# A change to a kernel

A Trainium2 kernel in Tile. Each change is traced through the code before it is run; then its result is given, and at the end why.

## The inputs

The reference program's inputs, by name, type and shape:

~~~text
x: float32 [16, 128, 1024]
ctx_4096: float32 [16, 128, 1024]
g_xattn: float32 [1]
g_ffn: float32 [1]
L0_xattn_Wq: float32 [1024, 1024]
L0_xattn_Wk: float32 [1024, 256]
L0_xattn_Wv: float32 [1024, 256]
L0_xattn_Wo: float32 [1024, 1024]
L0_ffn_W_gate: float32 [2752, 1024]
L0_ffn_W_up: float32 [2752, 1024]
L0_ffn_W_down: float32 [1024, 2752]
~~~

## The kernel

This version passes the check below.

~~~python
import math
from contextlib import ExitStack
import concourse.bass as bass
import concourse.tile as tile
from concourse import bass_isa, mybir
from concourse._compat import with_exitstack
from concourse.bass import ts
from concourse.masks import make_identity
F32 = mybir.dt.float32
F32R = mybir.dt.float32r
AF = mybir.ActivationFunctionType
ALU = mybir.AluOpType
PSUM = bass.MemoryType.PSUM
DRAM = bass.MemoryType.DRAM
P = 128
NTOK = 2048
D = 1024
KT = D // P
FF = 2752
NFT = 22
HALF = FF - 21 * P
KV = 8
G = 4
HD = 32
TB = 512
NBLK = NTOK // TB
BPB = TB // P
EPS = 1e-5
SCALE = 1.0 / math.sqrt(HD)
CHUNKS = (range(0, 8), range(8, 16), range(16, 22))
@with_exitstack
def flamingo_kernel(ctx: ExitStack, tc: tile.TileContext, x, ctxt, gx, gf, wqkv, wo, wgu, wd, out):
    nc = tc.nc
    def pool(name, side=None, space=None):
        kw = {"name": name, "bufs": 1}
        if side:
            kw["side"] = side
        if space:
            kw["space"] = space
        return tc.tile_pool(**kw)
    cst = ctx.enter_context(pool("cst", "left"))
    dr = ctx.enter_context(pool("dr", None, DRAM))
    psA = ctx.enter_context(pool("psA", None, PSUM))
    ap = ctx.enter_context(pool("ap", "left"))
    ident = cst.tile([P, P], F32, name="ident")
    make_identity(nc, ident)
    mhalf = cst.tile([P, 1], F32, name="mhalf")
    nc.gpsimd.memset(mhalf, -0.5)
    ones = cst.tile([P, KV], F32, name="ones")
    nc.gpsimd.memset(ones, 1.0)
    zeros = cst.tile([P, KV], F32, name="zeros")
    nc.gpsimd.memset(zeros, 0.0)
    gate = cst.tile([P, 2], F32, name="gate")
    nc.sync.dma_start(gate[:, 0:1], gx.partition_broadcast(P))
    nc.sync.dma_start(gate[:, 1:2], gf.partition_broadcast(P))
    tg = cst.tile([P, 2], F32, name="tg")
    nc.scalar.activation(tg, gate, AF.Tanh)
    qhd, qld, khd, kld, vd, x1d, xhd, xld = ([None] * NBLK for _ in range(8))
    for t in range(NBLK):
        qhd[t] = dr.tile([D, TB], F32, name=f"qhd{t}")
        qld[t] = dr.tile([D, TB], F32, name=f"qld{t}")
        khd[t] = dr.tile([KV * HD, TB], F32, name=f"khd{t}")
        kld[t] = dr.tile([KV * HD, TB], F32, name=f"kld{t}")
        vd[t] = dr.tile([TB, KV * 66], F32, name=f"vd{t}")
        x1d[t] = dr.tile([TB, D], F32, name=f"x1d{t}")
        xhd[t] = dr.tile([P, KT, TB], F32, name=f"xhd{t}")
        xld[t] = dr.tile([P, KT, TB], F32, name=f"xld{t}")
    def f32(a):
        return a.bitcast(F32)
    def split(h, l, src):
        nc.scalar.copy(h, src)
        nc.vector.tensor_tensor(l, src, f32(h), ALU.subtract)
    def mm3(ps, lh, ll, rh, rl, first, last):
        nc.tensor.matmul(ps, lh, rh, start=first, stop=False)
        nc.tensor.matmul(ps, lh, rl, start=False, stop=False)
        nc.tensor.matmul(ps, ll, rh, start=False, stop=last)
    def layernorm(sp, xt, xn):
        st = sp.tile([P, 2, 6], F32, name="bst", tag="bst", bufs=2)
        for i in range(2):
            nc.vector.bn_stats(st[:, i, :], xt[:, ts(i, 512)])
        mv = sp.tile([P, 2], F32, name="mv", tag="mv", bufs=2)
        nc.vector.bn_aggr(mv, st)
        ve = sp.tile([P, 1], F32, name="ve", tag="ve", bufs=2)
        nc.vector.tensor_scalar(ve, mv[:, 1:2], EPS, None, ALU.add)
        rs = sp.tile([P, 1], F32, name="rs", tag="rs", bufs=2)
        nc.gpsimd.tensor_tensor(rs, ve, mhalf, ALU.pow)
        nc.vector.tensor_scalar(xn, xt, mv[:, 0:1], rs, ALU.subtract, ALU.mult)
    def weight(sp, src, bufs=2, shape=(P, D)):
        raw = sp.tile([P, D], F32, name="wraw", tag="wraw", bufs=2)
        wh = sp.tile([P, D], F32R, name="wh", tag="wh", bufs=bufs)
        wl = sp.tile([P, D], F32R, name="wl", tag="wl", bufs=bufs)
        nc.sync.dma_start(raw, src)
        split(wh, wl, raw)
        return wh, wl
    def project(pp, t):
        ah = pp.tile([P, KT, TB], F32R, name="ah", tag="ah", bufs=2)
        al = pp.tile([P, KT, TB], F32R, name="al", tag="al", bufs=2)
        for k in range(KT):
            raw = pp.tile([P, TB], F32, name="craw", tag="craw", bufs=3)
            nc.sync.dma_start(raw, ctxt[ts(k, P), ts(t, TB)])
            split(ah[:, k, :], al[:, k, :], raw)
        for f in range(2):
            wh, wl = weight(pp, wqkv[8 + f])
            ps = psA.tile([P, TB], F32, name="mm", tag="mm", bufs=5)
            for k in range(KT):
                mm3(ps, wh[:, ts(k, P)], wl[:, ts(k, P)], ah[:, k, :], al[:, k, :], k == 0, k == KT - 1)
            eh = pp.tile([P, TB], F32R, name="eh", tag="eh", bufs=2)
            el = pp.tile([P, TB], F32R, name="el", tag="el", bufs=2)
            split(eh, el, ps)
            nc.sync.dma_start(khd[t][ts(f, P), :], f32(eh))
            nc.sync.dma_start(kld[t][ts(f, P), :], f32(el))
        wv = [weight(pp, wqkv[10 + i]) for i in range(2)]
        for b in range(BPB):
            ps = psA.tile([P, TB], F32, name="mm", tag="mm", bufs=5)
            for k in range(KT):
                wh, wl = wv[k // 4]
                s = ts(k % 4, 256)
                mm3(ps[:, :256], ah[:, k, ts(b, P)], al[:, k, ts(b, P)], wh[:, s], wl[:, s], k == 0, k == KT - 1)
            vt = pp.tile([P, KV, 66], F32R, name="vt", tag="vt", bufs=2)
            pv = ps[:, :256].rearrange("p (h d) -> p h d", d=HD)
            nc.scalar.copy(vt[:, :, 0:HD], pv)
            nc.vector.tensor_copy(vt[:, :, HD : HD + 1], ones.unsqueeze(2))
            nc.vector.tensor_copy(vt[:, :, 2 * HD + 1 :], zeros.unsqueeze(2))
            nc.vector.tensor_tensor(vt[:, :, HD + 1 : 2 * HD + 1], pv, f32(vt[:, :, 0:HD]), ALU.subtract)
            nc.sync.dma_start(vd[t][ts(b, P), :], f32(vt).rearrange("p h d -> p (h d)"))
        ah = pp.tile([P, KT, TB], F32R, name="ah", tag="ah", bufs=2)
        al = pp.tile([P, KT, TB], F32R, name="al", tag="al", bufs=2)
        for b in range(BPB):
            xt = pp.tile([P, D], F32, name="xt", tag="xt", bufs=2)
            nc.sync.dma_start(xt, x[ts(t * BPB + b, P), :])
            xn = pp.tile([P, D], F32, name="xn", tag="xn")
            layernorm(pp, xt, xn)
            for q in range(2):
                pt = psA.tile([P, 4, P], F32, name="tr", tag="tr", bufs=1)
                for i in range(4):
                    nc.tensor.transpose(pt[:, i, :], xn[:, ts(4 * q + i, P)], ident)
                s = (slice(None), slice(4 * q, 4 * q + 4), ts(b, P))
                split(ah[s], al[s], pt)
        for f in range(8):
            wh, wl = weight(pp, wqkv[f])
            ps = psA.tile([P, TB], F32, name="mm", tag="mm", bufs=5)
            for k in range(KT):
                mm3(ps, wh[:, ts(k, P)], wl[:, ts(k, P)], ah[:, k, :], al[:, k, :], k == 0, k == KT - 1)
            eh = pp.tile([P, TB], F32R, name="eh", tag="eh", bufs=2)
            el = pp.tile([P, TB], F32R, name="el", tag="el", bufs=2)
            split(eh, el, ps)
            nc.sync.dma_start(qhd[t][ts(f, P), :], f32(eh))
            nc.sync.dma_start(qld[t][ts(f, P), :], f32(el))
    def attend(wp, t):
        for b2 in range(BPB // 2):
            oh = ap.tile([P, KV, 2, P], F32R, name="oh", tag="oh")
            ol = ap.tile([P, KV, 2, P], F32R, name="ol", tag="ol")
            for bi in range(2):
                b = 2 * b2 + bi
                bt = ts(b, P)
                ks = ap.tile([96, KV, P], F32R, name="ks", tag="ks")
                kv_view = [a[t].rearrange("(h d) t -> d h t", d=HD)[:, :, bt] for a in (khd, kld)]
                nc.sync.dma_start(f32(ks[0:32]), kv_view[0])
                nc.sync.dma_start(f32(ks[32:64]), kv_view[1])
                nc.sync.dma_start(f32(ks[64:96]), kv_view[0])
                vt = ap.tile([P, KV, 66], F32R, name="vta", tag="vta", bufs=2)
                nc.sync.dma_start(f32(vt).rearrange("p h d -> p (h d)"), vd[t][bt, :])
                sums = ap.tile([P, 32], F32, name="sums", tag="sums")
                oraw = ap.tile([P, KV, P], F32, name="oraw", tag="oraw")
                for c in range(KV // 2):
                    qs = ap.tile([96, 2 * G, P], F32R, name="qs", tag="qs", bufs=2)
                    qv = [a[t].rearrange("(h d) t -> d h t", d=HD)[:, ts(c, 2 * G), bt] for a in (qhd, qld)]
                    nc.sync.dma_start(f32(qs[0:32]), qv[0])
                    nc.sync.dma_start(f32(qs[32:64]), qv[0])
                    nc.sync.dma_start(f32(qs[64:96]), qv[1])
                    dt_ = ap.tile([P, 2, TB], F32, name="dt", tag="dt", bufs=2)
                    for j in range(2):
                        ps = psA.tile([P, TB], F32, name="sc", tag="sc", bufs=1)
                        nc.tensor.matmul(ps, ks[:, 2 * c + j, :], qs[:, ts(j, G), :], start=True, stop=True)
                        ss = ap.tile([P, TB], F32, name="ss", tag="ss", bufs=2)
                        nc.scalar.copy(ss, ps)
                        mx = ap.tile([P, TB], F32, name="mx", tag="mx", bufs=2)
                        nc.gpsimd.partition_all_reduce(mx, ss, P, bass_isa.ReduceOp.max)
                        nc.vector.tensor_tensor(dt_[:, j, :], ss, mx, ALU.subtract)
                    nc.scalar.activation(dt_, dt_, AF.Exp, scale=SCALE)
                    ph = ap.tile([P, 2, TB], F32R, name="ph", tag="ph")
                    pl = ap.tile([P, 2, TB], F32R, name="pl", tag="pl")
                    split(ph, pl, dt_)
                    os_ = ap.tile([33, 2, TB], F32, name="os", tag="os", bufs=2)
                    for j in range(2):
                        po = psA.tile([P, TB], F32, name="av", tag="av", bufs=1)
                        h = 2 * c + j
                        nc.tensor.matmul(po[:33], vt[:, h, 0:33], ph[:, j, :], start=True, stop=False)
                        nc.tensor.matmul(po[:33], vt[:, h, 0:33], pl[:, j, :], start=False, stop=False)
                        nc.tensor.matmul(po[:33], vt[:, h, 33:66], ph[:, j, :], start=False, stop=True)
                        nc.scalar.copy(os_[:, j, :], po[:33])
                    for g in range(G):
                        nc.sync.dma_start(oraw[ts(g, HD), ts(c, 2), :], os_[0:32, :, ts(g, P)])
                    nc.sync.dma_start(sums[ts(c, 32), :], os_[32:33, :, :])
                rc = ap.tile([P, 32], F32, name="rc", tag="rc")
                nc.vector.reciprocal(rc, sums)
                rd = dr.tile([KV, G, P], F32, name="rd", tag="rd", bufs=2)
                nc.sync.dma_start(rd.rearrange("h g (a b) -> (h g a) b", b=32), rc)
                rr = ap.tile([P, KV, P], F32, name="rr", tag="rr")
                for g in range(G):
                    nc.sync.dma_start(rr[ts(g, HD)], rd[:, g, :].partition_broadcast(HD))
                nc.vector.tensor_tensor(oraw, oraw, rr, ALU.mult)
                split(oh[:, :, bi, :], ol[:, :, bi, :], oraw)
            x1 = [ap.tile([P, D], F32, name="x1", tag="x1", bufs=2) for _ in range(2)]
            for bi in range(2):
                nc.sync.dma_start(x1[bi], x[ts(t * BPB + 2 * b2 + bi, P), :])
            for dh in range(2):
                acc = [psA.tile([P, TB], F32, name="mm", tag="mm", bufs=5) for _ in range(2)]
                for u in range(4):
                    wh, wl = weight(wp, wo[2 * u : 2 * u + 2, :, ts(dh, TB)].rearrange("u p d -> p u d"), shape=(P, 2, TB))
                    for i in range(2):
                        kv = 2 * u + i
                        for bi in range(2):
                            mm3(acc[bi], oh[:, kv, bi, :], ol[:, kv, bi, :], wh[:, ts(i, TB)], wl[:, ts(i, TB)], kv == 0, kv == KV - 1)
                for bi in range(2):
                    s = x1[bi][:, ts(dh, TB)]
                    nc.vector.scalar_tensor_tensor(s, acc[bi], tg[:, 0:1], s, ALU.mult, ALU.add)
            for bi in range(2):
                b = 2 * b2 + bi
                nc.sync.dma_start(x1d[t][ts(b, P), :], x1[bi])
                xn = ap.tile([P, D], F32, name="xn2", tag="xn2")
                layernorm(ap, x1[bi], xn)
                for q in range(2):
                    pt = psA.tile([P, 4, P], F32, name="tr", tag="tr", bufs=1)
                    for i in range(4):
                        nc.tensor.transpose(pt[:, i, :], xn[:, ts(4 * q + i, P)], ident)
                    eh = ap.tile([P, 4, P], F32R, name="e2h", tag="e2h")
                    el = ap.tile([P, 4, P], F32R, name="e2l", tag="e2l")
                    split(eh, el, pt)
                    nc.sync.dma_start(xhd[t][:, ts(q, 4), ts(b, P)], f32(eh))
                    nc.sync.dma_start(xld[t][:, ts(q, 4), ts(b, P)], f32(el))
    def feed(fp, t):
        ah = fp.tile([P, KT, TB], F32R, name="fh", tag="fh")
        al = fp.tile([P, KT, TB], F32R, name="fl", tag="fl")
        for q in range(2):
            nc.sync.dma_start(f32(ah[:, ts(q, 4), :]), xhd[t][:, ts(q, 4), :])
            nc.sync.dma_start(f32(al[:, ts(q, 4), :]), xld[t][:, ts(q, 4), :])
        yr = fp.tile([P, BPB, D], F32, name="yr", tag="yr")
        nc.sync.dma_start(yr, x1d[t].rearrange("(b p) d -> p b d", p=P))
        def proj(unit):
            wh, wl = weight(fp, wgu[unit])
            ps = psA.tile([P, TB], F32, name="mm", tag="mm", bufs=5)
            for k in range(KT):
                mm3(ps, wh[:, ts(k, P)], wl[:, ts(k, P)], ah[:, k, :], al[:, k, :], k == 0, k == KT - 1)
            return ps
        for ci, chunk in enumerate(CHUNKS):
            hs = {}
            for f in chunk:
                n = P if f < 21 else HALF
                sg = fp.tile([P, TB], F32, name="sg", tag="sg", bufs=2)
                hh = fp.tile([P, TB], F32R, name="hh", tag="hh", bufs=9)
                hl = fp.tile([P, TB], F32R, name="hl", tag="hl", bufs=9)
                pg = proj(2 * f)
                nc.scalar.activation(sg[:n], pg[:n], AF.Silu)
                if f < 21:
                    pu = proj(2 * f + 1)
                    nc.vector.tensor_tensor(sg, pu, sg, ALU.mult)
                    split(hh, hl, sg)
                else:
                    up = fp.tile([P, TB], F32, name="up", tag="up")
                    nc.scalar.copy(up[:n], pg[n:])
                    nc.vector.tensor_tensor(sg[:n], up[:n], sg[:n], ALU.mult)
                    split(hh[:n], hl[:n], sg[:n])
                    nc.vector.tensor_copy(hh[n:], f32(hl[:n]))
                hs[f] = hh, hl
            fs = list(chunk)
            for dh in range(2):
                acc = [psA.tile([P, TB], F32, name="mm", tag="mm", bufs=5) for _ in range(BPB)]
                for u in range(0, len(fs), 2):
                    raw = fp.tile([P, D], F32, name="wraw", tag="wraw", bufs=2)
                    wh = fp.tile([P, D], F32R, name="wh", tag="wh", bufs=2)
                    wl = fp.tile([P, D], F32R, name="wl", tag="wl", bufs=2)
                    if fs[u + 1] < 21:
                        nc.sync.dma_start(
                            raw.rearrange("p (u d) -> p u d", u=2),
                            wd[ts(fs[u] // 2, 2 * P), ts(dh, TB)].rearrange("(u p) d -> p u d", p=P),
                        )
                    else:
                        nc.sync.dma_start(raw[:, :TB], wd[ts(fs[u], P), ts(dh, TB)])
                        for z in range(2):
                            nc.sync.dma_start(raw[ts(z, HALF), TB:], wd[21 * P :, ts(dh, TB)])
                    split(wh, wl, raw)
                    for i in range(2):
                        f = fs[u + i]
                        hh, hl = hs[f]
                        first, last = u + i == 0, u + i == len(fs) - 1
                        s = ts(i, TB)
                        for b in range(BPB):
                            if f < 21:
                                mm3(acc[b], hh[:, ts(b, P)], hl[:, ts(b, P)], wh[:, s], wl[:, s], first, last)
                            else:
                                nc.tensor.matmul(acc[b], hh[:, ts(b, P)], wh[:, s], start=first, stop=False)
                                nc.tensor.matmul(acc[b], hh[:HALF, ts(b, P)], wl[:HALF, s], start=False, stop=last)
                for b in range(BPB):
                    s = yr[:, b, ts(dh, TB)]
                    nc.vector.scalar_tensor_tensor(s, acc[b], tg[:, 1:2], s, ALU.mult, ALU.add)
                    if ci == len(CHUNKS) - 1:
                        nc.sync.dma_start(out[ts(t * BPB + b, P), ts(dh, TB)], s)
    with pool("pp", "right") as pp:
        project(pp, 0)
        attend(pp, 0)
        for t in range(1, NBLK):
            project(pp, t)
    with pool("fp", "right") as fp:
        for t in range(NBLK):
            if t + 1 < NBLK:
                attend(fp, t + 1)
            feed(fp, t)
def kernel(**inputs):
    import numpy as np
    import concourse.bacc as bacc
    from concourse.bass_utils import run_bass_kernel_spmd as run
    c = np.ascontiguousarray
    w = {k[3:]: np.asarray(v) for k, v in inputs.items() if k.startswith("L0_")}
    def units(a):
        return c(a.reshape(KT, P, -1, P).transpose(2, 1, 0, 3).reshape(-1, P, D))
    g, u = w["ffn_W_gate"].T, w["ffn_W_up"].T
    n = 21 * P
    gu = np.empty((43, P, D), np.float32)
    gu[0:42:2] = units(c(g[:, :n]))
    gu[1:42:2] = units(c(u[:, :n]))
    gu[42:] = units(np.concatenate([g[:, n:], u[:, n:]], axis=1))
    wv = w["xattn_Wv"].reshape(2, 4, P, 256).transpose(0, 2, 1, 3).reshape(2, P, D)
    arrays = {
        "in_x": c(np.asarray(inputs["x"]).reshape(NTOK, D)),
        "in_ctxt": c(np.asarray(inputs["ctx_4096"]).reshape(NTOK, D).T),
        "in_gx": c(np.asarray(inputs["g_xattn"]).reshape(1)),
        "in_gf": c(np.asarray(inputs["g_ffn"]).reshape(1)),
        "in_wqkv": np.concatenate([units(w["xattn_Wq"]), units(w["xattn_Wk"]), wv]),
        "in_wo": c(w["xattn_Wo"].reshape(KV, P, D)),
        "in_wgu": gu,
        "in_wd": c(w["ffn_W_down"].T),
    }
    nc = bacc.Bacc("TRN2", target_bir_lowering=False, num_devices=1)
    args = [nc.dram_tensor(k, a.shape, mybir.dt.from_np(a.dtype), kind="ExternalInput").ap() for k, a in arrays.items()]
    args.append(nc.dram_tensor("out_x", (NTOK, D), F32, kind="ExternalOutput").ap())
    with tile.TileContext(nc) as tc:
        flamingo_kernel(tc, *args)
    r = run(nc, [arrays], core_ids=[0])
    return r.results[0]["out_x"].reshape(16, P, D)
~~~

## The check

Each version is built for the chip and then run in the instruction-level simulator with its race detector on. The run must end, and the outputs must be finite and agree with the reference within bounds. A version can fail by a data race, a semaphore race, a deadlock, NaN or inf, wrong values, a read of memory that it has not written, or a refusal by the build. The simulator fills memory that was never written with NaN and refuses most reads of bytes that still belong to an earlier tile. Tile gives a tile its slot at its first write; tiles of one tag take their slots in the order in which the code first writes them, while other ready work may be reordered; a deadlock over slots is found when the kernel is built. The race detector takes semaphore waits and drains, with what follows from them, as order. Queue order serves between TensorE's matmuls and transposes, except in the row-tile case below; on another engine it does not order a compute instruction's write after an earlier compute instruction's read, whatever the distance. It also counts as data races, when nothing orders them, two engines on one PSUM bank and 32-partition quadrant, reads included; two matmuls from different row tiles of one tiling mode into one bank and quadrant; and two Pool instructions in which different Q7 cores both read or both write the same 16 partitions, the cores being counted from each operand's start partition. A wait on an engine's compute instruction covers its earlier compute instructions. Most reads of SBUF or PSUM bytes last written under another tensor's name are refused, padding included.

## Change 1, to the kernel above

~~~diff
--- before.py
+++ after.py
@@ -27,7 +27,7 @@
 BPB = TB // P
 EPS = 1e-5
 SCALE = 1.0 / math.sqrt(HD)
-CHUNKS = (range(0, 8), range(8, 16), range(16, 22))
+CHUNKS = (range(0, 6), range(6, 12), range(12, 18), range(18, 22))
 @with_exitstack
 def flamingo_kernel(ctx: ExitStack, tc: tile.TileContext, x, ctxt, gx, gf, wqkv, wo, wgu, wd, out):
     nc = tc.nc
@@ -85,11 +85,11 @@
         rs = sp.tile([P, 1], F32, name="rs", tag="rs", bufs=2)
         nc.gpsimd.tensor_tensor(rs, ve, mhalf, ALU.pow)
         nc.vector.tensor_scalar(xn, xt, mv[:, 0:1], rs, ALU.subtract, ALU.mult)
-    def weight(sp, src, bufs=2, shape=(P, D)):
-        raw = sp.tile([P, D], F32, name="wraw", tag="wraw", bufs=2)
-        wh = sp.tile([P, D], F32R, name="wh", tag="wh", bufs=bufs)
-        wl = sp.tile([P, D], F32R, name="wl", tag="wl", bufs=bufs)
-        nc.sync.dma_start(raw, src)
+    def weight(sp, src, pre="w", bufs=2):
+        raw = sp.tile([P, D], F32, name=pre + "raw", tag=pre + "raw", bufs=bufs)
+        wh = sp.tile([P, D], F32R, name=pre + "h", tag=pre + "h", bufs=bufs)
+        wl = sp.tile([P, D], F32R, name=pre + "l", tag=pre + "l", bufs=bufs)
+        (nc.scalar if pre == "w" else nc.sync).dma_start(raw, src)
         split(wh, wl, raw)
         return wh, wl
     def project(pp, t):
@@ -101,7 +101,7 @@
             split(ah[:, k, :], al[:, k, :], raw)
         for f in range(2):
             wh, wl = weight(pp, wqkv[8 + f])
-            ps = psA.tile([P, TB], F32, name="mm", tag="mm", bufs=5)
+            ps = psA.tile([P, TB], F32, name="mm", tag="mm", bufs=4)
             for k in range(KT):
                 mm3(ps, wh[:, ts(k, P)], wl[:, ts(k, P)], ah[:, k, :], al[:, k, :], k == 0, k == KT - 1)
             eh = pp.tile([P, TB], F32R, name="eh", tag="eh", bufs=2)
@@ -111,7 +111,7 @@
             nc.sync.dma_start(kld[t][ts(f, P), :], f32(el))
         wv = [weight(pp, wqkv[10 + i]) for i in range(2)]
         for b in range(BPB):
-            ps = psA.tile([P, TB], F32, name="mm", tag="mm", bufs=5)
+            ps = psA.tile([P, TB], F32, name="mm", tag="mm", bufs=4)
             for k in range(KT):
                 wh, wl = wv[k // 4]
                 s = ts(k % 4, 256)
@@ -128,17 +128,16 @@
         for b in range(BPB):
             xt = pp.tile([P, D], F32, name="xt", tag="xt", bufs=2)
             nc.sync.dma_start(xt, x[ts(t * BPB + b, P), :])
-            xn = pp.tile([P, D], F32, name="xn", tag="xn")
-            layernorm(pp, xt, xn)
+            layernorm(pp, xt, xt)
             for q in range(2):
-                pt = psA.tile([P, 4, P], F32, name="tr", tag="tr", bufs=1)
+                pt = psA.tile([P, 4, P], F32, name="ao", tag="ao", bufs=2)
                 for i in range(4):
-                    nc.tensor.transpose(pt[:, i, :], xn[:, ts(4 * q + i, P)], ident)
+                    nc.tensor.transpose(pt[:, i, :], xt[:, ts(4 * q + i, P)], ident)
                 s = (slice(None), slice(4 * q, 4 * q + 4), ts(b, P))
                 split(ah[s], al[s], pt)
         for f in range(8):
             wh, wl = weight(pp, wqkv[f])
-            ps = psA.tile([P, TB], F32, name="mm", tag="mm", bufs=5)
+            ps = psA.tile([P, TB], F32, name="mm", tag="mm", bufs=4)
             for k in range(KT):
                 mm3(ps, wh[:, ts(k, P)], wl[:, ts(k, P)], ah[:, k, :], al[:, k, :], k == 0, k == KT - 1)
             eh = pp.tile([P, TB], F32R, name="eh", tag="eh", bufs=2)
@@ -161,7 +160,7 @@
                 vt = ap.tile([P, KV, 66], F32R, name="vta", tag="vta", bufs=2)
                 nc.sync.dma_start(f32(vt).rearrange("p h d -> p (h d)"), vd[t][bt, :])
                 sums = ap.tile([P, 32], F32, name="sums", tag="sums")
-                oraw = ap.tile([P, KV, P], F32, name="oraw", tag="oraw")
+                oraw = ap.tile([P, KV, P], F32, name="big", tag="big", bufs=2)
                 for c in range(KV // 2):
                     qs = ap.tile([96, 2 * G, P], F32R, name="qs", tag="qs", bufs=2)
                     qv = [a[t].rearrange("(h d) t -> d h t", d=HD)[:, ts(c, 2 * G), bt] for a in (qhd, qld)]
@@ -172,11 +171,11 @@
                     for j in range(2):
                         ps = psA.tile([P, TB], F32, name="sc", tag="sc", bufs=1)
                         nc.tensor.matmul(ps, ks[:, 2 * c + j, :], qs[:, ts(j, G), :], start=True, stop=True)
-                        ss = ap.tile([P, TB], F32, name="ss", tag="ss", bufs=2)
+                        ss = dt_[:, j, :]
                         nc.scalar.copy(ss, ps)
                         mx = ap.tile([P, TB], F32, name="mx", tag="mx", bufs=2)
                         nc.gpsimd.partition_all_reduce(mx, ss, P, bass_isa.ReduceOp.max)
-                        nc.vector.tensor_tensor(dt_[:, j, :], ss, mx, ALU.subtract)
+                        nc.vector.tensor_tensor(ss, ss, mx, ALU.subtract)
                     nc.scalar.activation(dt_, dt_, AF.Exp, scale=SCALE)
                     ph = ap.tile([P, 2, TB], F32R, name="ph", tag="ph")
                     pl = ap.tile([P, 2, TB], F32R, name="pl", tag="pl")
@@ -196,7 +195,7 @@
                 nc.vector.reciprocal(rc, sums)
                 rd = dr.tile([KV, G, P], F32, name="rd", tag="rd", bufs=2)
                 nc.sync.dma_start(rd.rearrange("h g (a b) -> (h g a) b", b=32), rc)
-                rr = ap.tile([P, KV, P], F32, name="rr", tag="rr")
+                rr = ap.tile([P, KV, P], F32, name="big", tag="big", bufs=2)
                 for g in range(G):
                     nc.sync.dma_start(rr[ts(g, HD)], rd[:, g, :].partition_broadcast(HD))
                 nc.vector.tensor_tensor(oraw, oraw, rr, ALU.mult)
@@ -205,9 +204,9 @@
             for bi in range(2):
                 nc.sync.dma_start(x1[bi], x[ts(t * BPB + 2 * b2 + bi, P), :])
             for dh in range(2):
-                acc = [psA.tile([P, TB], F32, name="mm", tag="mm", bufs=5) for _ in range(2)]
+                acc = [psA.tile([P, TB], F32, name="ao", tag="ao", bufs=2) for _ in range(2)]
                 for u in range(4):
-                    wh, wl = weight(wp, wo[2 * u : 2 * u + 2, :, ts(dh, TB)].rearrange("u p d -> p u d"), shape=(P, 2, TB))
+                    wh, wl = weight(ap, wo[2 * u : 2 * u + 2, :, ts(dh, TB)].rearrange("u p d -> p u d"), "wo", 1)
                     for i in range(2):
                         kv = 2 * u + i
                         for bi in range(2):
@@ -218,10 +217,10 @@
             for bi in range(2):
                 b = 2 * b2 + bi
                 nc.sync.dma_start(x1d[t][ts(b, P), :], x1[bi])
-                xn = ap.tile([P, D], F32, name="xn2", tag="xn2")
+                xn = ap.tile([P, D], F32, name="big", tag="big", bufs=2)
                 layernorm(ap, x1[bi], xn)
                 for q in range(2):
-                    pt = psA.tile([P, 4, P], F32, name="tr", tag="tr", bufs=1)
+                    pt = psA.tile([P, 4, P], F32, name="ao", tag="ao", bufs=2)
                     for i in range(4):
                         nc.tensor.transpose(pt[:, i, :], xn[:, ts(4 * q + i, P)], ident)
                     eh = ap.tile([P, 4, P], F32R, name="e2h", tag="e2h")
@@ -239,7 +238,7 @@
         nc.sync.dma_start(yr, x1d[t].rearrange("(b p) d -> p b d", p=P))
         def proj(unit):
             wh, wl = weight(fp, wgu[unit])
-            ps = psA.tile([P, TB], F32, name="mm", tag="mm", bufs=5)
+            ps = psA.tile([P, TB], F32, name="mm", tag="mm", bufs=4)
             for k in range(KT):
                 mm3(ps, wh[:, ts(k, P)], wl[:, ts(k, P)], ah[:, k, :], al[:, k, :], k == 0, k == KT - 1)
             return ps
@@ -248,8 +247,8 @@
             for f in chunk:
                 n = P if f < 21 else HALF
                 sg = fp.tile([P, TB], F32, name="sg", tag="sg", bufs=2)
-                hh = fp.tile([P, TB], F32R, name="hh", tag="hh", bufs=9)
-                hl = fp.tile([P, TB], F32R, name="hl", tag="hl", bufs=9)
+                hh = fp.tile([P, TB], F32R, name="hh", tag="hh", bufs=7)
+                hl = fp.tile([P, TB], F32R, name="hl", tag="hl", bufs=7)
                 pg = proj(2 * f)
                 nc.scalar.activation(sg[:n], pg[:n], AF.Silu)
                 if f < 21:
@@ -265,20 +264,20 @@
                 hs[f] = hh, hl
             fs = list(chunk)
             for dh in range(2):
-                acc = [psA.tile([P, TB], F32, name="mm", tag="mm", bufs=5) for _ in range(BPB)]
+                acc = [psA.tile([P, TB], F32, name="mm", tag="mm", bufs=4) for _ in range(BPB)]
                 for u in range(0, len(fs), 2):
                     raw = fp.tile([P, D], F32, name="wraw", tag="wraw", bufs=2)
                     wh = fp.tile([P, D], F32R, name="wh", tag="wh", bufs=2)
                     wl = fp.tile([P, D], F32R, name="wl", tag="wl", bufs=2)
                     if fs[u + 1] < 21:
-                        nc.sync.dma_start(
+                        nc.scalar.dma_start(
                             raw.rearrange("p (u d) -> p u d", u=2),
                             wd[ts(fs[u] // 2, 2 * P), ts(dh, TB)].rearrange("(u p) d -> p u d", p=P),
                         )
                     else:
-                        nc.sync.dma_start(raw[:, :TB], wd[ts(fs[u], P), ts(dh, TB)])
+                        nc.scalar.dma_start(raw[:, :TB], wd[ts(fs[u], P), ts(dh, TB)])
                         for z in range(2):
-                            nc.sync.dma_start(raw[ts(z, HALF), TB:], wd[21 * P :, ts(dh, TB)])
+                            nc.scalar.dma_start(raw[ts(z, HALF), TB:], wd[21 * P :, ts(dh, TB)])
                     split(wh, wl, raw)
                     for i in range(2):
                         f = fs[u + i]
~~~

### Trace

**Step 1: hunks in order.**
- `CHUNKS`: four ranges (6, 6, 6, 4) instead of 8, 8, 6.
- `weight`: names and tags built from `pre`. `raw` takes `bufs`. The load goes to the scalar queue for "w" and to sync otherwise.
- `project`: `mm` 5→4 slots. Layernorm runs in place on `xt`, so `xn` is gone. `pt` moves from `tr` (1) to `ao` (2).
- `attend`: `oraw`, `rr` and `xn` share tag `big` (2). `ss` becomes `dt_[:, j, :]`. `acc` moves to `ao`. The Wo weights move to pool `ap`, tags `woraw`/`woh`/`wol`, 1 slot each.
- `feed`: `mm` 4, `hh`/`hl` 9→7, Wd loads on the scalar queue.

**Step 2: PSUM banks.** `mm` 4 + `ao` 2 + `sc` 1 + `av` 1 = 8 banks of 2 KiB, the whole of PSUM. The `ao` shapes `[P, 4, P]` and `[P, TB]` are both 2048 bytes. All five remaining `mm` sites say `bufs=4`. No `tr` is left.

**Step 3: SBUF bytes per partition.**
- `ap` before: oh, ol 16384; ks 4096; vta 4224; sums 128; oraw 4096; qs 8192; dt 8192; ss 4096; mx 4096; ph, pl 8192; os 8192; rc 128; rr 4096; x1 8192; xn2 4096; e2h, e2l 4096; layernorm smalls 320. Total 90816.
- `ap` after: −4096 (ss) −12288 (oraw, rr, xn2) +8192 (big) +12288 (wo) = 94912.
- `pp` after: ah, al 65536; craw 6144; weights 24576; eh, el 8192; vt 4224; xt 8192; smalls 320 = 117184. It was 121280 with `xn`.
- `cst` about 672 in both versions.
- First phase after: 94912 + 117184 + 672 = 212768, under 212992 (208 KiB). The version before gives the same 212768: `ap` gains 4096 and `pp` loses 4096.
- `fp` after: fh, fl, yr 49152; weights 24576; sg 4096; hh, hl 28672; up 2048 = 108544. Phase total 204128.

Both phases fit.

**Step 4: can `mm` with 4 slots deadlock in `feed`?** In a chunk, `pg` and `pu` are live together, two slots. The down projection opens `acc[0..3]`, four slots. First writes come in code order: pu of the chunk's last f, then acc[0] to acc[3], then acc[0] of dh=1. Each earlier projection tile is released by its Silu, its multiply or, for f=21, the copy into `up`, none of which needs a later `mm` tile. dh=1 acc[0] waits for the dh=0 `scalar_tensor_tensor`, which needs only finished matmuls. Four are never exceeded in program order, so no cycle forms.

**Step 5: `hh`/`hl` with 7 slots.** Chunk 0 writes f=0..5 in slots 0..5, and f=6 takes slot 6. f=7 waits for a release by chunk 0's down matmuls. Those need `mm`, `wraw`, `wh` and `wl` slots, whose first writes precede those of f=7 in each tag. A middle chunk of 6 behaves the same. The last chunk has 4. No hold-and-wait appears.

**Step 6: chunk indices.** Pairs start at even f: 0, 2, 4; 6, 8, 10; 12, 14, 16; 18, 20. `ts(fs[u] // 2, 2 * P)` gives rows 1536..1791 for f=12 and 2304..2559 for f=18. Pair (20, 21) takes the else branch: rows 2560..2687 in the left half and 2688..2751 twice in the right half, so `raw` is full. `first` is true at u+i=0. `last` is true at 5, or at 3 in the last chunk, where f=21 carries `stop=last`. `yr` adds once per chunk, and `out` is stored only at `ci == len(CHUNKS) - 1` = 3, after four adds. Every f from 0 to 21 occurs once. The values hold.

**Step 7: in-place layernorm.** `bn_stats` reads `xt`, then `tensor_scalar(xn, xt, ...)` writes the same addresses elementwise. The two-port hazard that the Trainium skill describes concerns partly overlapping operands (VectorE page, Mode 2×_2P); here source and destination coincide, so each port writes only elements that it has read itself. Transposes read the normalised `xt`, and nothing later wants the raw x: `attend` reloads it from `x`. The `xt` slot for b=2 waits for b=0's transposes.

**Step 8: `ss` inside `dt_`.** ACT copies PSUM to `dt_[:, j, :]`, Pool reads it and writes `mx`, and DVE writes `ss` from `ss` and `mx`. Could DVE overwrite while Pool reads? DVE reads `mx`, the output of that same Pool operation, so its wait covers the read. j=1 touches the other 2048 bytes. Exp reads both halves after both subtractions. `dt` has two slots, and c=2 reuses c=0's after its `split`. The reduce operand is a `[P, 512]` SBUF slice with unit step, and the DVE inputs all start at partition 0.

**Step 9: tag `big`.** For bi=0, oraw takes A and rr takes B. rr's last reader is the multiply; oraw's is `split`. bi=1's oraw and rr reuse them, then xn for bi=0 and bi=1. At most two are live. Are any bytes read from a previous owner? oraw is covered by g=0..3 (32 partitions each) and c=0..3 (2 heads each), all 128×8×128. rr is covered by four 32-partition DMAs. xn is wholly written by `tensor_scalar`. All are full before a read.

**Step 10: tag `ao` and the Wo weights.** For each dh, acc[0] and acc[1] hold both slots through u=0..3, each group in its own bank, with `start` at kv=0 and `stop` at kv=7. No transpose lies between their first writes. dh=1 waits for the two DVE adds, and pt follows. `project(pp, 1)`'s pt comes after `attend(pp, 0)`'s tiles in code order, and `attend` waits on nothing from it. With one `woh` slot, u=1's copy waits for u=0's last matmul, which needs only the open accumulators. Each `split` of pt reads it by ACT and then by DVE, ordered through `f32(h)`, so no two-reader bank conflict arises.

**Step 11: scalar-queue loads.** Reloading `wraw` for weight n+2 must follow the ACT copy and DVE subtract of weight n. ACT queue order would not prove the copy finished. Tile tracks both readers and gives waits; also the subtract reads `h`, so its completion follows the copy's. Plain uncast copies are legal from ACT, since the Trainium skill makes it one of the two HWDGE issuers (DMA page). Queues filled in the scheduler's dependency order cannot form a cycle between the ACT-issued load and the DVE subtract. `split` still waits on the full load.

**Step 12: names and pools.** `woraw`, `woh`, `wol` collide with no tag of `ap` (`oh`, `ol` are distinct). The dropped `shape` argument was never used, and the tile and source forms are as before. `feed`'s `wraw`/`wh`/`wl` match `weight`'s tags and bufs=2. The `wp` argument is now idle.

**Step 13: weighing.** No fault was found. The tightest count is the first phase's SBUF total, which is unchanged at 212768. The riskiest new access is DVE's in-place write of `ss` over bytes that Pool reads, closed by `nc.vector.tensor_tensor(ss, ss, mx, ALU.subtract)` reading `mx`. Residual risk lies in the builder's slot scheduling with exactly four `acc` tiles. The forecast is a pass.

Verdict before the run: it passes the check (chance of passing: 90 in 100).

### Result

The version passed the check.

## Why change 1 passed

A near version was refused by the build:

~~~text
ValueError: Not enough space for pool "pp" with 118.4375 kb per partition, max_allocated=0 in MemoryType.SB. There was 110.5 kb per partition left
  Pool allocated at kernel.py:299
  line 338, in kernel: flamingo_kernel(tc, *args)
~~~

From that version to this one (the hunks that bear on the fault; 2 others are left out):

~~~diff
--- before.py
+++ after.py
@@ -129,10 +129,9 @@
             xt = pp.tile([P, D], F32, name="xt", tag="xt", bufs=2)
             nc.sync.dma_start(xt, x[ts(t * BPB + b, P), :])
-            xn = pp.tile([P, D], F32, name="xn", tag="xn")
-            layernorm(pp, xt, xn)
+            layernorm(pp, xt, xt)
             for q in range(2):
                 pt = psA.tile([P, 4, P], F32, name="ao", tag="ao", bufs=2)
                 for i in range(4):
-                    nc.tensor.transpose(pt[:, i, :], xn[:, ts(4 * q + i, P)], ident)
+                    nc.tensor.transpose(pt[:, i, :], xt[:, ts(4 * q + i, P)], ident)
                 s = (slice(None), slice(4 * q, 4 * q + 4), ts(b, P))
                 split(ah[s], al[s], pt)
@@ -173,9 +172,9 @@
                         ps = psA.tile([P, TB], F32, name="sc", tag="sc", bufs=1)
                         nc.tensor.matmul(ps, ks[:, 2 * c + j, :], qs[:, ts(j, G), :], start=True, stop=True)
-                        ss = ap.tile([P, TB], F32, name="ss", tag="ss", bufs=2)
+                        ss = dt_[:, j, :]
                         nc.scalar.copy(ss, ps)
                         mx = ap.tile([P, TB], F32, name="mx", tag="mx", bufs=2)
                         nc.gpsimd.partition_all_reduce(mx, ss, P, bass_isa.ReduceOp.max)
-                        nc.vector.tensor_tensor(dt_[:, j, :], ss, mx, ALU.subtract)
+                        nc.vector.tensor_tensor(ss, ss, mx, ALU.subtract)
                     nc.scalar.activation(dt_, dt_, AF.Exp, scale=SCALE)
                     ph = ap.tile([P, 2, TB], F32R, name="ph", tag="ph")
~~~

The place nearest to breaking is SBUF space in the first phase, where `cst`, `ap` and `pp` are live together. The message decides it: a pool must fit in what the earlier pools leave.

In the near version `pp` needs 118.4375 KiB = 121280 bytes and 110.5 KiB = 113152 are left, so it is 8128 short. Two edits separate it from the passing version here. `layernorm(pp, xt, xt)` drops `xn`, a `[P, D]` F32 tile of 4096 bytes, so `pp` needs 117184. `ss = dt_[:, j, :]` drops tag `ss`, two slots of 2048 bytes in `ap`, so 117248 are left. The 8192 bytes exceed the shortfall by 64. Either edit alone would still be refused (by this count, not run).

Both reuses keep the values. Source and destination of the last `tensor_scalar` coincide exactly, and raw `x` is loaded again in `attend`. `nc.vector.tensor_tensor(ss, ss, mx, ALU.subtract)` overwrites what Pool reads, but it needs `mx`, the output of that same Pool instruction, so its wait covers the read. The Trainium skill's VectorE page warns of partial overlap in the two-port modes, which neither reuse creates.

On a chip. No chip run of this version is shown, and a pass in the simulator leaves that open.

The trace in hindsight. The forecast was right. Step 3 decided it: its 121280 for `pp` with `xn` is exactly the message's 118.4375 KiB, and its 117184 is right. Step 3 is false in its total of 212768 set against a bound of 212992 (208 KiB), taken together: the pair implies 224 bytes spare, while the message gives 113152 + 4096 − 117184 = 64. Either the limit is 212832 or the "about 672" for `cst` and the 94912 for `ap` miss 160 bytes; the message does not say which. The other sums recount correctly. Steps 4, 5 and 10 left slot deadlock as the doubt in step 13; the passing build settles it. Step 11 leans on how Tile orders both queues.

To carry over. When a change adds tags to a pool that stays open beside another, sum both pools in bytes with every tag's slots. Where a tile is dropped by working in place, check that the operands coincide exactly and that the overwriting instruction depends on the other engine's read.
